# A change to a kernel

A Trainium2 kernel in raw Bass. Each change is traced through the code before it is run; then its result is given, and at the end why.

## The inputs

From the reference program:

~~~python
kernel_name = 'mk_xattn_ffn_d1_seqx_r4_42dba7'
~~~

The reference program's inputs, by name, type and shape:

~~~text
x: float32 [4, 512, 512]
ctx_2048: float32 [4, 512, 512]
L0_xattn_q_w: float32 [512, 2048]
L0_xattn_q_b: float32 [2048]
L0_xattn_k_w: float32 [512, 2048]
L0_xattn_k_b: float32 [2048]
L0_xattn_v_w: float32 [512, 2048]
L0_xattn_v_b: float32 [2048]
L0_xattn_ki_w: float32 [512, 2048]
L0_xattn_ki_b: float32 [2048]
L0_xattn_vi_w: float32 [512, 2048]
L0_xattn_vi_b: float32 [2048]
L0_xattn_o_w: float32 [2048, 512]
L0_xattn_o_b: float32 [512]
L0_xattn_nq_s: float32 [2048]
L0_xattn_nkt_s: float32 [2048]
L0_xattn_nki_s: float32 [2048]
L0_ffn_w1: float32 [1408, 512]
L0_ffn_w2: float32 [512, 1408]
L0_ffn_w3: float32 [1408, 512]
~~~

## The kernel

This version passes the check below. Parts that the changes do not touch are left out, as marked.

~~~python
from contextlib import ExitStack
import concourse.bass as bass
from concourse import mybir
ALU = mybir.AluOpType
ACT = mybir.ActivationFunctionType
F32 = mybir.dt.float32
F16 = mybir.dt.float16
BF16 = mybir.dt.bfloat16
U32 = mybir.dt.uint32
AX = mybir.AxisListType
RMAX = bass.bass_isa.ReduceOp.max
RADD = bass.bass_isa.ReduceOp.add
P = 128
NB, S, D = 4, 512, 512
H, DH = 16, 128
INNER = H * DH
N_IMG = 257
NT = S // P
NK = D // P
NC = 4
HC = H // NC
F = 1408
NF = F // P
FCH = [(0, 512), (512, 512), (1024, 384)]
# ... lines 25 to 27 left out
SP_ = 4096.0
# ... lines 29 to 34 left out
def build(nc, x, ctx_in, q_w, q_b, k_w, k_b, v_w, v_b, ki_w, ki_b, vi_w, vi_b, o_w, o_b,
          nq_s, nkt_s, nki_s, w1, w2, w3, out):
    ctx = ExitStack()
    with ctx:
        def sb(name, shape, dt):
            return ctx.enter_context(nc.sbuf_tensor(name, shape, dt))
        def pb(name, shape, dt=F32):
            return ctx.enter_context(nc.psum_tensor(name, shape, dt))
        def sem(name):
            return ctx.enter_context(nc.semaphore(name))
        v_last = nc.dram_tensor("v_last", [NB, INNER], F32).ap()
        w_split = nc.dram_tensor("w_split", [6, NC, P, 2, NK * 512], F16).ap()
        ffn_t = nc.dram_tensor("ffn_t", [3, P, NK * F], BF16).ap()
        x_mid = nc.dram_tensor("x_mid", [NB - 1, P, NT, D], F32).ap()
        qt = sb("qt", [P, 2, H, S], F16)
        kt = sb("kt", [P, 2, H, S], F16)
        vt = sb("vt", [P, 2, NT, INNER], F16)
        wa = sb("wa", [P, 2, 2, NK, 512], F16)
        wb = sb("wb", [P, 2, 2, NK, 512], F16)
        xc = sb("xc", [P, 2, 2, NK, S], F16)
        xt = xc[:, 0]
        ct = xc[:, 1]
# ... lines 57 to 64 stand in the diff
        vlast = wide[0:NB, :, :].rearrange("p c n -> p (c n)")
        xres = sb("xres", [P, NT, D], F32)
        acc_q = sb("acc_q", [P, 512], F32)
        acc_k = sb("acc_k", [P, 512], F32)
# ... lines 69 to 71 left out
        ident = sb("ident", [P, P], F32)
# ... lines 73 to 76 left out
        par = sb("par", [P, 8, H], F32)
        bvo = sb("bvo", [P, H], F32)
        clf = sb("clf", [P, NK * NB], F32)
        clt = sb("clt", [P, 2, NK * NB], F16)
# ... lines 81 to 90 left out
        avec = sb("avec", [P, 3, H], F32)
        bvec = sb("bvec", [P, 3, H], F32)
        bvs = sb("bvs", [P, 2, H], F16)
# ... lines 94 to 100 left out
        fmx = sb("fmx", [P, 6], F32)
        ffac = sb("ffac", [P, 3, TILES], F32)
        fhs = sb("fhs", [P, 2], F32)
        smax = sb("smax", [P, 8, 2], F32)
# ... lines 105 to 115 stand in the diff
        wtr = wb[:, :, :, :, :].rearrange("p s a k n -> p (s a k n)").bitcast(BF16)[:, 0:NK * F]
        cl_rows = otmp[0:NB, :]
        fw = kt[:, :, :, :].rearrange("p a h s -> p (a h s)").bitcast(BF16)
        xall = vt[:, :, :, :].rearrange("p a t n -> p (a t n)").bitcast(F32).rearrange("p (t n) -> p t n", t=TILES)
# ... lines 120 to 130 left out
        f_x = buf[:, 0, :]
        f_xr = buf[:, 1, :]
        f_xq = buf[:, 2, 0:256].bitcast(BF16)
        f_xqt = buf[:, 2, 256:512].bitcast(BF16)
# ... lines 135 to 138 left out
        f_hqt = carve(F, BF16)
        f_y = carve(512, F32)
        f_d = otmp[:, :]
# ... lines 142 to 148 stand in the diff
        s_qstage = [sem(f"q_w_chunk{c}_loaded") for c in range(NC)]
        s_raw32 = [sem(f"raw_chunk{i}_loaded") for i in range(7)]
        s_par = sem("parameter_rows_loaded")
# ... lines 152 to 159 left out
        s_wlo = sem("weight_low_made")
# ... lines 161 to 177 left out
        s_ilo = sem("inputs_low_made")
# ... lines 179 to 184 left out
        s_qkl = sem("qk_low_made")
        s_acc = sem("squares_summed")
# ... lines 187 to 191 left out
        s_vls = sem("v_of_last_image_keys_stored")
# ... lines 193 to 197 left out
        s_vlo = sem("v_low_made")
        s_smm = sem("scores_multiplied")
        s_rdy = sem("maxima_negated")
# ... lines 201 to 210 stand in the diff
        s_op = sem("output_multiplied")
        s_of = sem("o_w_chunk_in_wa_used")
        s_xob = sem("x_plus_bias_made")
        s_res = sem("residual_made")
# ... lines 215 to 254 left out
        def rwait(eng, s, value):
            eng.wait_ge(s, value)
            eng.nop(nofuse=True)
# ... lines 258 to 264 left out
        SPLITS = [[(WQ, 0, 0), (WQ, 1, 1)], [(WQ, 2, 0), (WKI, 0, 2)], [(WQ, 3, 1), (WKI, 1, 3)],
# ... lines 266 to 270 left out
        ORDER = [e for group in SPLITS for e in group]
# ... lines 272 to 277 left out
        def source(n):
            w, c, _ = ORDER[n]
# ... lines 280 to 282 left out
            return raw[RAW_OF[r]], s_raw32[RAW_OF[r]], 16 * RAW_OF[:r + 1].count(RAW_OF[r])
        def numbered(step):
            n0 = sum(len(g) for g in SPLITS[:step])
            return [(n0 + i,) + e for i, e in enumerate(SPLITS[step])]
        def made(w, c):
            return [e[:2] for e in ORDER].index((w, c)) + 1
        def slot_of(slot):
            return (wa, wb)[slot // 2][:, slot % 2]
        def chunks(eng, first, c0, c1):
            if first:
                yield from range(c0, c1)
            else:
                with eng.Fori(c0, c1) as c:
                    yield c
        def slots(eng, first):
            for cc in chunks(eng, first, 0, 2):
                for j in range(2):
                    yield cc, j
        CR8, CR4, CR3, CR2, CR1 = 8, 4, 3, 2, 1
        LCH_VAR, LCH_CS, LCH_PER = 9, 13, 18
        CH_SC, CH_RQ, CH_RK, CH_PER = 30, 31, 32, 46
# ... lines 304 to 311 stand in the diff
            gg, qq = g - (1 if q < lag else 0) - (1 if q + SLOTS < lag else 0), (q - lag) % SLOTS
            if isinstance(g, int) and not 0 <= gg < TURNS:
                return None
            return gg, qq
        def pipeline(eng, slot):
            for g in (0, 1):
                for q in range(SLOTS):
                    slot(g, q)
            with eng.Fori(2, TURNS) as g:
                for q in range(SLOTS):
                    slot(g, q)
            for g in (TURNS, TURNS + 1):
                for q in range(SLOTS):
                    slot(g, q)
        def batches(eng, batch):
            batch(0, True, False)
            with eng.Fori(1, NB - 1) as b:
                batch(b, False, False)
            batch(NB - 1, False, True)
        def inside(t):
            return not isinstance(t, int) or 0 <= t < TILES
# ... lines 333 to 339 left out
        def t_is(t, n):
            return isinstance(t, int) and t == n
# ... lines 342 to 347 left out
        def _(sp):
            for v in range(8):
                sp.dma_start(par_rows[v * H:(v + 1) * H, :],
                             par_dram[v].rearrange("(h d) -> h d", h=H)).then_inc(s_par, 16)
            sp.dma_start(cl_rows, ctx_in[:, N_IMG - 1, :]).then_inc(s_clr, 16)
# ... lines 353 to 392 left out
            def first_batch():
                for n, (w, c, slot) in enumerate(ORDER):
                    sp.wait_ge(s_wlo, n + 1)
# ... lines 396 to 402 left out
                    if (w, c) == (WV, 1):
                        sp.wait_ge(s_qkl, 32 + CR4)
                        sp.wait_ge(s_acc, 32 + CR4)
                        load_inputs(1)
                for slot in range(4):
                    sp.wait_ge(s_wst[slot], 16 * [e[2] for e in ORDER].count(slot))
                sp.wait_ge(s_tst, 16 * 3)
# ... lines 410 to 415 stand in the diff
                  .then_inc(s_mid, 16)
# ... lines 417 to 422 stand in the diff
                        sp.wait_ge(s_of, 2 * b + c - 1)
                    else:
                        sp.wait_ge(s_qk, b * 32 + (c - 1) * HC)
# ... lines 426 to 428 left out
                sp.wait_ge(s_op, 4 * b + CR4)
                rwait(sp, s_mid, 16 * b + CR1)
# ... lines 431 to 439 left out
                for c in range(NC):
# ... lines 441 to 446 left out
                    if c == 1 and not last:
                        sp.wait_ge(s_qkl, b * 32 + 32 + CR4)
                        rwait(sp, s_acc, b * 32 + 32 + CR4)
                        load_inputs(b + 1)
                    if c == 2:
                        rwait(sp, s_bch, b * CH_PER + CH_PER)
                        sp.dma_start(vlast[0:1, :], v_last[bass.ds(b, 1), :]).then_inc(s_vll, 16)
# ... lines 454 to 459 stand in the diff
            sp.wait_ge(s_vlo, 16 * NB + CR4)
            sp.dma_start(x_first, x_mid_b[:, 0]).then_inc(s_xfirst, 16)
            sp.wait_ge(s_raw, NB * 64 + CR4)
            sp.dma_start(w1t, ffn_t[0, :, :]).then_inc(s_fw[0], 16)
            sp.dma_start(w3t, ffn_t[1, :, :]).then_inc(s_fw[1], 16)
            sp.wait_ge(s_pv, NB * H + CR2)
            sp.dma_start(xall_b[:, 0], x_mid_b[:, 0]).then_inc(s_xall[0], 16)
            sp.dma_start(xall_b[:, 1:NB - 1], x_mid_b[:, 1:NB - 1]).then_inc(s_xall[1], 16)
            sp.wait_ge(s_op, 4 * NB + CR4)
            sp.dma_start(w2t, ffn_t[2, :, :]).then_inc(s_fw[2], 16)
            sp.wait_ge(s_lnm, 8 * NB)
            sp.dma_start(xall_b[:, NB - 1], xres[:, :, :]).then_inc(s_xall[2], 16)
            with sp.Fori(0, TILES) as t:
                rwait(sp, s_fy, t + 1 + CR1)
# ... lines 474 to 476 left out
        def _(pool):
            pool.memset(ident[:, :], 0.0).then_inc(s_const, 1)
# ... lines 479 to 481 left out
            pool.affine_select(out=ident[:, :], in_=ident[:, :], compare_op=ALU.not_equal, fill=1.0, base=0,
                               pattern=[[-1, P]], channel_multiplier=1).then_inc(s_const, 1)
            pool.wait_ge(s_const, 3)
            pool.tensor_copy(identb[:, :], ident[:, :]).then_inc(s_identb, 1)
# ... lines 486 to 491 stand in the diff
                    pool.partition_all_reduce(amx[:, w:w + 1], mx[:, w:w + 1], P, RADD).then_inc(s_amx, 1)
            def context_max(b):
                rwait(pool, s_cmx, b + 1)
                pool.partition_all_reduce(amx[:, 17:18], mx[:, 17:18], P, RMAX).then_inc(s_camx, 1)
            def batch(b, first, last):
                for ph, dst in ((0, qt), (1, kt)):
                    with pool.Fori(0, NC) as c:
# ... lines 499 to 502 left out
                if not last:
                    context_max(b + 1)
                def add_bias():
                    rwait(pool, s_xres, 16 * b + 16)
                    for t in range(NT):
                        pool.tensor_tensor(xres[:, t, :], xres[:, t, :], obb[:, :], ALU.add).then_inc(s_xob, 1)
                if not first:
                    add_bias()
                def slot(g, q):
                    at = tile_at(g, q, LAG_MAX)
                    if at:
                        gg, qq = at
                        rwait(pool, s_raw, b * 64 + gg * SLOTS + qq + 1 + CR4)
                        pool.tensor_scalar(snmax[:, qq, :], smax[:, qq, :], -1.0, None, ALU.mult).then_inc(s_rdy, 1)
# ... lines 517 to 526 stand in the diff
                    pool.wait_ge(s_obb, 16 + 2)
                    add_bias()
            context_max(0)
            pool.wait_ge(s_clm, 1)
# ... lines 531 to 534 left out
            def x_quant(t):
                rwait(pool, s_fa, (t + 1) * FA_PER)
                rwait(pool, s_fxq, t + CR1)
                pool.tensor_scalar(f_xr, f_x, fhs[:, 0:1], MAGIC, ALU.mult, ALU.add).then_inc(s_fxr, 1)
                rwait(pool, s_fxr, t * 2 + 1 + CR1)
                pool.tensor_scalar(f_xr, f_xr, MAGIC + 127.0, MAGIC - 128.0, ALU.min, ALU.max).then_inc(s_fxr, 1)
                rwait(pool, s_fxr, t * 2 + 2 + CR1)
                rwait(pool, s_fxe, t + CR1)
                pool.tensor_scalar(f_xq, f_xr, MAGIC, None, ALU.subtract).then_inc(s_fxq, 1)
            def final(t):
                rwait(pool, s_fyr, t + 1 + CR1)
                rwait(pool, s_fout, 16 * t + CR1)
                pool.tensor_tensor(f_y, f_d, xrow(t), ALU.add).then_inc(s_fy, 1)
# ... lines 548 to 556 left out
        def _(act):
            for s, n in ((s_qks, CR4), (s_fxe, CR1), (s_he, CR1), (s_hq, CR1),
                         (s_fyr, CR1)):
                act.sem_inc(s, n)
            act.wait_ge(s_identb, 2)
            m = 0
            for w in range(3):
# ... lines 564 to 571 left out
                for g, nb in enumerate(BLK):
                    act.wait_ge(s_ttr, m + 1)
                    src = bank[m % 2].bitcast(BF16)[:, 0:nb * P]
                    act.activation(wtr[:, col:col + nb * P], src, ACT.Copy).then_inc(s_tev, 1)
# ... lines 576 to 603 left out
            def batch(b, first, last):
# ... lines 605 to 609 left out
                for c in chunks(act, first, 0, NC):
                    for i in range(4):
# ... lines 612 to 614 left out
                        rwait(act, s_qkl, n + 1)
# ... lines 616 to 618 left out
                        rwait(act, s_acc, n + 1)
# ... lines 620 to 624 left out
                for c in chunks(act, first, 0, NC):
                    for i in range(4):
# ... lines 627 to 629 left out
                        rwait(act, s_qkl, n + 1)
# ... lines 631 to 635 left out
                        rwait(act, s_acc, n + 1)
# ... lines 637 to 643 left out
                if first:
                    act.wait_ge(s_wlo, made(WV, 1))
                for c in range(NC):
                    if first:
# ... lines 648 to 650 left out
                        act.activation(vlast[:, c * 512:(c + 1) * 512], bank[4][0:NB, :], ACT.Identity,
                                       scale=csc[0:NB, 2:3]).then_inc(s_vle, 1)
# ... lines 653 to 663 left out
                    if c >= 2:
                        if not first:
                            act.wait_ge(s_vll, 16 * b)
                        rwait(act, s_vlo, b * 16 + c * 4 + 3 + CR4)
# ... lines 668 to 676 left out
                if not last:
# ... lines 678 to 680 left out
                def slot(g, q):
                    at = tile_at(g, q, LAG_EXP)
                    if at:
                        gg, qq = at
                        n = b * 64 + gg * SLOTS + qq
                        act.wait_ge(s_rdy, n + 1)
                        act.activation(buf[:, qq, 0:N_IMG], buf[:, qq, 0:N_IMG], ACT.Exp,
# ... lines 688 to 705 stand in the diff
                        rwait(act, s_pv, b * H + h + 1 + CR2)
                        act.activation(head(qt, 0, h), o_bank[at[1] // NT], ACT.Copy, scale=sc[:, 7:8])\
                           .then_inc(s_ohi, 1)
                    if last and t_is(g, TURNS) and q == FFN_SLOT:
# ... lines 710 to 712 left out
            def ffn_root(part):
                act.wait_ge(s_lnf, part * LNF_STEPS + 1)
                act.activation(lnf[:, 1, LN_PARTS[part]], lnf[:, 0, LN_PARTS[part]], ACT.Sqrt).then_inc(s_fsq, 1)
# ... lines 716 to 721 stand in the diff
            def x_norm(t):
                if not t_is(t, 0):
                    rwait(act, s_fxr, 2 * t)
                src = x_first[:, t, :] if isinstance(t, int) and t < 3 else xrow(t)
                act.activation(f_x, src, ACT.Identity, scale=lnf[:, 1, bass.ds(t, 1)],
                               bias=lnf[:, 4, bass.ds(t, 1)]).then_inc(s_fxn, 1)
            def x_evac(t):
                act.wait_ge(s_fxt, t + 1)
                act.activation(f_xqt, bank[0].bitcast(BF16)[:, 0:512], ACT.Copy).then_inc(s_fxe, 1)
            def silu(t, f):
                c0, n = FCH[f]
                act.wait_ge(s_gu, t * 3 + f + 1)
                rwait(act, s_h, t * 3 + f + 1)
                act.activation(f_sg[:, c0:c0 + n], bank[1 + 2 * (f % 2)][:, 0:n], ACT.Silu,
                               scale=ffac[:, 0, bass.ds(t, 1)]).then_inc(s_sil, 1)
            def h_quant(t):
                act.wait_ge(s_hr, t * 2 + 2 + CR1)
                act.activation(f_hq, f_h2, ACT.Identity, bias=unmagic[:, 0:1]).then_inc(s_hq, 1)
            def h_evac(t):
                for u, (c0, n) in enumerate(((0, 1024), (1024, F - 1024))):
                    act.wait_ge(s_ht, t * 2 + u + 1)
                    act.activation(f_hqt[:, c0:c0 + n], bank[5 + u].bitcast(BF16)[:, 0:n], ACT.Copy)\
                       .then_inc(s_he, 1)
            def down_scaled(t):
                act.wait_ge(s_y, t + 1)
                rwait(act, s_fy, t + CR1)
                act.activation(f_d, bank[7], ACT.Copy, scale=ffac[:, 2, bass.ds(t, 1)]).then_inc(s_fyr, 1)
# ... lines 749 to 751 left out
            def body(t):
# ... lines 753 to 765 left out
                if t_is(t, 0):
                    ffn_root(1)
                    act.wait_ge(s_xall[0], 16)
                if t_is(t, 1):
# ... lines 770 to 777 left out
        def _(dve):
            n_ch = [0]
            def step(ins):
# ... lines 781 to 788 stand in the diff
                kind, w = ITEMS[n]
                st = stage[n % 3]
                dve.wait_ge(s_stage[n % 3], 16 * (n // 3 + 1))
# ... lines 792 to 796 left out
                dve.tensor_reduce(mx[:, w:w + 1], st, AX.X, ALU.add, apply_absolute_value=True).then_inc(s_mx, 1)
# ... lines 798 to 800 left out
                step(dve.tensor_scalar(st, st, isc[:, w:w + 1], MAGIC, ALU.mult, ALU.add))
# ... lines 802 to 804 left out
            step(dve.tensor_copy(clf[:, :], bank[4][:, 0:NK * NB]))
# ... lines 806 to 816 left out
            def chain(s, per, t):
                m = [0]
                def link(ins, wait=True):
                    m[0] += 1
                    ins.then_inc(s, 1)
# ... lines 822 to 832 left out
            def layernorm(b):
# ... lines 834 to 853 left out
                for t in range(NT):
                    dve.tensor_scalar(bufb[:, t, :], bufb[:, t, :], lnag[:, t, 0:1], lnr[:, 3, t:t + 1],
                                      ALU.subtract, ALU.mult).then_inc(s_xn, 1)
                assert m[0] == LCH_PER, m[0]
            def x_low(b):
                for k in range(NK):
                    dve.wait_ge(s_ihi, b * 8 + k + 1)
                    dve.scalar_tensor_tensor(out=xt[:, 1, k, :], in0=x_bank[k], scalar=SX, in1=xt[:, 0, k, :],
                                             op0=ALU.mult, op1=ALU.subtract).then_inc(s_ilo, 1)
            def context_low(b):
                for k in range(NK):
                    dve.wait_ge(s_ihi, b * 8 + 4 + k + 1)
                    dve.scalar_tensor_tensor(out=ct[:, 1, k, :], in0=bank[4 + k], scalar=sc[:, 0:1],
                                             in1=ct[:, 0, k, :], op0=ALU.mult, op1=ALU.subtract)\
                       .then_inc(s_ilo, 1)
            def split_low(step):
                for n, w, c, slot in numbered(step):
                    dve.wait_ge(s_whi, n + 1)
                    high, low = (slot_of(slot)[:, a].rearrange("p k n -> p (k n)") for a in range(2))
                    dve.scalar_tensor_tensor(out=low, in0=source(n)[0], scalar=sw[:, w:w + 1], in1=high,
                                             op0=ALU.mult, op1=ALU.subtract).then_inc(s_wlo, 1)
            def batch(b, first, last):
# ... lines 876 to 911 left out
                for ph, dst, acc in ((0, qt, acc_q), (1, kt, acc_k)):
                    for c in chunks(dve, first, 0, NC):
                        for i in range(4):
# ... lines 915 to 917 left out
                            dve.tensor_tensor(head(dst, 1, h), bufa[:, i, :], head(dst, 0, h), ALU.subtract)\
                               .then_inc(s_qkl, 1)
                            dve.wait_ge(s_qks, n + 1 + CR4)
                            dve.wait_ge(s_acc, n + CR4)
                            dve.tensor_tensor(acc[:, :], acc[:, :], bufb[:, i, :], ALU.add).then_inc(s_acc, 1)
                        if first:
                            split_low(1 + 4 * ph + c)
                def norms():
                    if not first:
                        dve.wait_ge(s_vls, 16)
# ... lines 928 to 954 left out
                for c in range(NC):
                    for i in range(4):
# ... lines 957 to 960 left out
                        dve.scalar_tensor_tensor(out=low, in0=bank[i], scalar=cs, in1=high,
                                                 op0=ALU.mult, op1=ALU.subtract).then_inc(s_vlo, 1)
# ... lines 963 to 968 left out
                    if c >= 2:
                        rwait(dve, s_rhi, 2 * b + c - 1)
                        high, low = (vt[0:1, a, 2, ROW_COLS[c - 2]] for a in range(2))
                        dve.scalar_tensor_tensor(out=low, in0=vlast[0:1, ROW_COLS[c - 2]], scalar=gsc[0:1, 3:4],
                                                 in1=high, op0=ALU.mult, op1=ALU.subtract).then_inc(s_rlo, 1)
# ... lines 974 to 977 left out
                if not last:
# ... lines 979 to 981 left out
                def slot(g, q):
                    at = tile_at(g, q, LAG_NORM)
                    if at:
                        gg, qq = at
                        dve.wait_ge(s_exp, b * 64 + gg * SLOTS + qq + 1)
                        dve.reciprocal(srec[:, qq, :], ssum[:, qq, :]).then_inc(s_rec, 1)
                    at = tile_at(g, q, LAG_MAX)
                    if at:
# ... lines 990 to 996 stand in the diff
                                                           scalar=-3.0e38, op0=ALU.mult, op1=ALU.max,
                                                           accum_out=smax[:, qq, k:k + 1])
                        ins.then_inc(s_raw, 1)
# ... lines 1000 to 1010 stand in the diff
                        dve.wait_ge(s_ohi, b * H + h + 1)
                        dve.scalar_tensor_tensor(out=head(qt, 1, h), in0=o_bank[at[1] // NT], scalar=sc[:, 7:8],
                                                 in1=head(qt, 0, h), op0=ALU.mult, op1=ALU.subtract)\
                           .then_inc(s_olo, 1)
                    if first and t_is(g, TURNS) and q == 0:
                        dve.wait_ge(s_obb, 16)
                        dve.wait_ge(s_obm, 1)
                        dve.scalar_tensor_tensor(out=ob_row[0:1, :], in0=bank[3][0:1, :], scalar=bsc[0:1, 2:3],
                                                 in1=ob_row[0:1, :], op0=ALU.mult, op1=ALU.add).then_inc(s_obb, 1)
                        dve.wait_ge(s_obm, 2)
                        dve.tensor_copy(obb[:, :], bank[3]).then_inc(s_obb, 1)
                    if last and t_is(g, TURNS) and q == FFN_SLOT + 1:
# ... lines 1023 to 1025 left out
                for i in range(4):
                    dve.wait_ge(s_op, b * 4 + i + 1 + CR4)
                    dve.scalar_tensor_tensor(out=xres[:, i, :], in0=s_bank[i], scalar=sc[:, 4:5],
                                             in1=xres[:, i, :], op0=ALU.mult, op1=ALU.add).then_inc(s_res, 1)
            nf = [0]
            def lf(ins):
                nf[0] += 1
                ins.then_inc(s_lnf, 1)
                dve.wait_ge(s_lnf, nf[0])
            def layernorm_factors(part):
                f = [lnf[:, k, LN_PARTS[part]] for k in range(5)]
                mean, var = lnm[:, LN_PARTS[part], 0], lnm[:, LN_PARTS[part], 1]
                dve.wait_ge(s_lnk, NB - 1 + part)
# ... lines 1039 to 1053 left out
            def residual_statistics(b):
                for i in range(4):
                    rwait(dve, s_res, b * 4 + i + 1 + CR4)
# ... lines 1057 to 1073 left out
            def hidden(t, f):
                c0, n = FCH[f]
                dve.wait_ge(s_sil, t * 3 + f + 1)
                rwait(dve, s_hr, 2 * t + CR1)
# ... lines 1078 to 1080 left out
            def hidden_max(t, f):
                c0, n = FCH[f]
                rwait(dve, s_h, t * 3 + f + 1 + CR3)
                dve.tensor_reduce(fmx[:, 2 + f:3 + f], f_h[:, c0:c0 + n], AX.X, ALU.max,
                                  apply_absolute_value=True).then_inc(s_fc, 1)
            def h_scale(t):
# ... lines 1087 to 1094 left out
                rwait(dve, s_hq, t + CR1)
                dve.tensor_scalar(f_h2, f_h, fhs[:, 1:2], MAGIC, ALU.mult, ALU.add).then_inc(s_hr, 1)
                rwait(dve, s_hr, 2 * t + 1 + CR1)
# ... lines 1098 to 1104 left out
            for c in range(NC):
                chunk, loaded, value = source(ORDER.index((WQ, c, c % 2)))
                dve.wait_ge(loaded, value)
                ins = dve.tensor_reduce(mx[:, 18 + c:19 + c], chunk, AX.X, ALU.max, apply_absolute_value=True)
# ... lines 1109 to 1140 left out
            def body(t):
# ... lines 1142 to 1158 left out
                if t_is(t, 0):
                    residual_statistics(NB - 1)
                    layernorm_factors(1)
# ... lines 1162 to 1168 stand in the diff
            pe.wait_ge(s_par, 16 * 8)
            pe.wait_ge(s_clr, 16)
            for k in range(NK):
                pe.transpose(bank[4][:, k * NB:(k + 1) * NB], cl_rows[:, k * P:(k + 1) * P], ident[0:NB, 0:NB])
            pe.transpose(bank[7][:, 0:P], par_rows[:, :], ident[:, :]).then_inc(s_part, 1)
            m = 0
            for w in range(3):
# ... lines 1176 to 1180 left out
                at = 0
                for nb in BLK:
                    if m >= 2:
                        pe.wait_ge(s_tev, m - 1)
                    for q in range(nb):
                        a, k = blocks[at + q]
                        mm = pe.transpose(bank[m % 2].bitcast(BF16)[:, q * P:(q + 1) * P],
                                          tv[:, a, k * P:(k + 1) * P], identb[:, :])
                    mm.then_inc(s_ttr, 1)
# ... lines 1190 to 1192 left out
            def triple(dst, lh, ll, rh, rl, first, last):
                pe.matmul(dst, lh, rh, start=first, stop=False)
                pe.matmul(dst, lh, rl, start=False, stop=False)
                return pe.matmul(dst, ll, rh, start=False, stop=last)
            def project(dst, lhs, rhs):
                for k in range(NK):
                    mm = triple(dst, lhs(0, k), lhs(1, k), rhs(0, k), rhs(1, k), k == 0, k == NK - 1)
                return mm
            def transpose_x(b):
                pe.wait_ge(s_xn, 4 * b + 4)
                for k in range(NK):
                    for t in range(NT):
                        mm = pe.transpose(x_bank[k][:, t * P:(t + 1) * P], bufb[:, t, k * P:(k + 1) * P],
                                          ident[:, :])
                    mm.then_inc(s_itr, 1)
            def transpose_context(b):
                pe.wait_ge(s_cmx, b + 1)
                pe.wait_ge(s_ilo, 8 * b + 4)
                for k in range(NK):
                    for t in range(NT):
                        mm = pe.transpose(bank[4 + k][:, t * P:(t + 1) * P], bufa[:, t, k * P:(k + 1) * P],
                                          ident[:, :])
                    mm.then_inc(s_itr, 1)
# ... lines 1216 to 1219 left out
            def batch(b, first, last):
                rwait(pe, s_ilo, 8 * b + 8)
                for cc, j in slots(pe, first):
                    if first:
                        pe.wait_ge(s_wlo, made(WQ, cc * 2 + j))
                    else:
                        pe.wait_ge(s_wal[j], ((b - 1) * 7 + cc + 1) * 16)
                    for i in range(HC):
                        pe.wait_ge(s_res, 4 * b + i + 1)
                        pe.wait_ge(s_qks, b * 32 + (cc * 2 + j) * 4 + i + 1)
                        mm = project(bank[i], lambda a, k: wa[:, j, a, k, i * P:(i + 1) * P],
                                     lambda a, k: xt[:, a, k, :])
                        mm.then_inc(s_qk, 1)
                for cc, j in slots(pe, first):
                    if first:
                        pe.wait_ge(s_wlo, max(made(WKI, cc * 2 + j), made(WK, cc * 2 + j)))
# ... lines 1236 to 1238 left out
                    for i in range(HC):
# ... lines 1240 to 1242 left out
                        mm = project(bank[i][:, N_IMG:S], lambda a, k: wa[:, j, a, k, i * P:(i + 1) * P],
                                     lambda a, k: ct[:, a, k, N_IMG:S])
                        mm.then_inc(s_qk, 1)
                pe.wait_ge(s_acc, b * 32 + 16 + CR4)
                for i in range(NT):
                    mm = pe.matmul(bank[5][:, i:i + 1], acc_q[:, i * P:(i + 1) * P], ones[:, 0:1],
                                   start=True, stop=True)
                mm.then_inc(s_ssq, 1)
                for c in range(NC):
                    cc, j = c // 2, c % 2
                    if first:
                        pe.wait_ge(s_wlo, max(made(WVI, c), made(WV, c)))
# ... lines 1255 to 1263 left out
                    for i in range(4):
                        if c == 0:
                            pe.wait_ge(s_qks, b * 32 + 28 + i + 1 + CR4)
                        pe.wait_ge(s_vlo, b * 16 + c * 4 + i + 1)
                        w = wa if i in (2, 3) else wb
                        mm = project(bank[i], lambda a, k: ct[:, a, k, i * P:(i + 1) * P],
                                     lambda a, k: w[:, j, a, k, :])
                        mm.then_inc(s_v, 1)
# ... lines 1272 to 1276 left out
                    if c == 0:
                        pe.wait_ge(s_acc, b * 32 + 32 + CR4)
                        pe.matmul(bank[7], ones[:, :], acc_k[:, :], start=True, stop=True).then_inc(s_ssq, 1)
                if not last:
                    transpose_context(b + 1)
                rwait(pe, s_vlo, b * 16 + 16 + CR4)
                def bias_row():
                    pe.wait_ge(s_ch, BVS_STEPS)
                    for h in range(H):
                        w = (wa, wb)[h // (2 * HC)][:, h // HC % 2]
                        mm = triple(bank[3][0:1, :], bvs[:, 0, h:h + 1], bvs[:, 1, h:h + 1], w[:, 0, h % HC, :],
                                    w[:, 1, h % HC, :], h == 0, h == H - 1)
                    mm.then_inc(s_obm, 1)
# ... lines 1290 to 1293 left out
                def slot(g, q):
                    at = tile_at(g, q, 0)
                    if at:
                        i, n, h = q % NT, b * 64 + g * SLOTS + q, g * 2 + q // NT
                        rwait(pe, s_raw, n + 1)
# ... lines 1299 to 1327 stand in the diff
                    if isinstance(g, int) and g == TURNS and q < 7:
                        if q == 0:
                            for j in range(2):
                                if first:
                                    pe.wait_ge(s_wlo, len(ORDER))
# ... lines 1333 to 1335 left out
                            pe.wait_ge(s_raw, b * 64 + 64 + CR4)
                        pe.wait_ge(s_olo, b * H + 2 * q + 2 + CR2)
                        if first and q == 0:
                            bias_row()
                        for i in range(NT):
                            if first and q == 0 and i == 3:
                                bias_spread()
                            for h in (2 * q, 2 * q + 1):
                                mm = output_tile(h, i, h == 0, False)
                        if 2 * q + 2 in (HC, 2 * HC):
                            mm.then_inc(s_of, 1)
                pipeline(pe, slot)
                for h in (H - 2, H - 1):
                    pe.wait_ge(s_olo, b * H + h + 1 + CR2)
                    for i in range(NT):
                        mm = output_tile(h, i, False, h == H - 1)
                        if h == H - 1:
                            mm.then_inc(s_op, 1)
# ... lines 1354 to 1359 left out
            pe.wait_ge(s_res, 4 * (NB - 1) + 1 + CR4)
            def x_turn(t):
                pe.wait_ge(s_fxq, t + 1 + CR1)
                pe.wait_ge(s_fxe, t + CR1)
                for k in range(NK):
                    mm = pe.transpose(bank[0].bitcast(BF16)[:, k * P:(k + 1) * P], f_xq[:, k * P:(k + 1) * P],
                                      identb[:, :])
                mm.then_inc(s_fxt, 1)
            def gate_up(t):
                pe.wait_ge(s_fxe, t + 1 + CR1)
                for f, (c0, n) in enumerate(FCH):
                    pe.wait_ge(s_h, t * 3 + f // 2 + CR3)
                    for u, w in enumerate((w1t, w3t)):
                        for k in range(NK):
                            mm = pe.matmul(bank[1 + u + 2 * (f % 2)][:, 0:n], f_xqt[:, k * P:(k + 1) * P],
                                           w[:, k * F + c0:k * F + c0 + n], start=(k == 0), stop=(k == NK - 1))
                    mm.then_inc(s_gu, 1)
            def h_turn(t):
                pe.wait_ge(s_hq, t + 1 + CR1)
                pe.wait_ge(s_he, 2 * t + CR1)
                for u, (k0, k1) in enumerate(((0, 8), (8, NF))):
                    for k in range(k0, k1):
                        mm = pe.transpose(bank[5 + u].bitcast(BF16)[:, (k - k0) * P:(k - k0 + 1) * P],
                                          f_hq[:, k * P:(k + 1) * P], identb[:, :])
                    mm.then_inc(s_ht, 1)
            def down(t):
                pe.wait_ge(s_fw[2], 16)
                pe.wait_ge(s_he, 2 * t + 2 + CR1)
                pe.wait_ge(s_fyr, t + CR1)
                for k in range(NF):
                    mm = pe.matmul(bank[7], f_hqt[:, k * P:(k + 1) * P], w2t[:, k * D:(k + 1) * D],
                                   start=(k == 0), stop=(k == NF - 1))
                mm.then_inc(s_y, 1)
# ... lines 1393 to 1402 left out
            pe.wait_ge(s_res, 4 * NB + CR4)
# ... lines 1404 to 1419 left out
    for i, (shape, dtype) in enumerate(_OUTS):
# ... lines 1421 to 1425 left out
~~~

## The check

Each version is built for the chip and then run in the instruction-level simulator with its race detector on. The run must end, and the outputs must be finite and agree with the reference within bounds. A version can fail by a data race, a semaphore race, a deadlock, NaN or inf, wrong values, a read of memory that it has not written, or a refusal by the build. The simulator fills memory that was never written with NaN and refuses most reads of bytes that still belong to an earlier tile. The race detector takes semaphore waits and drains, with what follows from them, as order. Queue order serves between TensorE's matmuls and transposes, except in the row-tile case below; on another engine it does not order a compute instruction's write after an earlier compute instruction's read, whatever the distance. It also counts as data races, when nothing orders them, two engines on one PSUM bank and 32-partition quadrant, reads included; two matmuls from different row tiles of one tiling mode into one bank and quadrant; and two Pool instructions in which different Q7 cores both read or both write the same 16 partitions, the cores being counted from each operand's start partition. A wait on an engine's compute instruction covers its earlier compute instructions. Most reads of SBUF or PSUM bytes last written under another tensor's name are refused, padding included.

## Change 1, to the kernel above

~~~diff
--- before.py
+++ after.py
@@ -57,8 +57,7 @@
         buf = sb("buf", [P, 8, 512], F32)
         bufa = buf[:, 0:4, :]
         bufb = buf[:, 4:8, :]
-        pth = sb("pth", [P, 2, NT, S], F16)
-        ptl = sb("ptl", [P, 2, NT, S], F16)
+        pt = sb("pt", [P, 2, 2 * NT, S], F16)
         wide = sb("wide", [P, 4, 512], F32)
         otmp = wide[:, 0, :]
         rtmp = wide[:, 1:4, :]
@@ -105,11 +104,12 @@
         snmax = sb("snmax", [P, 8, 2], F32)
         ssum = sb("ssum", [P, 8, 2], F32)
         srec = sb("srec", [P, 8, 2], F32)
+        srp = sb("srp", [P, 8, 2], F32)
         stage = [qt[:, :, :, :].bitcast(F32).rearrange("p a h s -> p (a h s)"),
                  kt[:, :, :, :].bitcast(F32).rearrange("p a h s -> p (a h s)"),
                  vt[:, :, :, :].bitcast(F32).rearrange("p a t n -> p (a t n)")]
-        raw = [pth[:, :, :, :].bitcast(F32).rearrange("p a t s -> p (a t s)"),
-               ptl[:, :, :, :].bitcast(F32).rearrange("p a t s -> p (a t s)")]
+        raw = [pt[:, a].rearrange("p t s -> p (t s)").bitcast(F32) for a in range(2)]
+        p16 = wide[:, :, :].bitcast(F16)
         raw += [stage[2][:, c * 2048:(c + 1) * 2048] for c in range(NC)]
         raw.append(xres[:, :, :].rearrange("p t n -> p (t n)"))
         tern = wa[:, :, :, :, :].rearrange("p s a k n -> p (s a k n)").bitcast(BF16)[:, 0:NK * F]
@@ -142,7 +142,7 @@
         psum = pb("psum", [P, 8, 512])
         bank = [psum[:, i, :] for i in range(8)]
         x_bank = [bank[5], bank[6], bank[7], bank[4]]
-        s_bank, t_bank, o_bank = bank[0:4], bank[4:6], bank[6:8]
+        s_bank, o_bank = bank[0:4], bank[6:8]
         s_const = sem("constants_made")
         s_identb = sem("bf16_identity_made")
         s_stage = [sem(f"stage{i}_loaded") for i in range(3)]
@@ -201,10 +201,9 @@
         s_raw = sem("maxima_made")
         s_exp = sem("exponentials_made")
         s_rec = sem("sums_inverted")
-        s_pn = sem("probabilities_normalised")
-        s_tmm = sem("probabilities_transposed")
-        s_pth = sem("pt_high_made")
-        s_ptl = sem("pt_low_made")
+        s_pn = sem("probabilities_high_made")
+        s_plo = sem("probabilities_low_made")
+        s_pt = [sem(f"probabilities_of_slot{q}_transposed") for q in range(8)]
         s_pv = sem("values_multiplied")
         s_ohi = sem("o_high_made")
         s_olo = sem("o_low_made")
@@ -304,8 +303,9 @@
         FA_PER, FC_PER, LNF_STEPS = 4, 7, 7
         SLOTS = 2 * NT
         TURNS = H // 2
-        LAG_MAX, LAG_EXP, LAG_NORM, LAG_T, LAG_LOW = 1, 3, 4, 6, 7
-        LAG_PV, LAG_O, LAG_OLOW = 11, 14, 15
+        LAG_MAX, LAG_EXP, LAG_NORM, LAG_LOW = 1, 3, 4, 6
+        LAG_PV, LAG_O, LAG_OLOW = 12, 15, 16
+        P_SLOTS = 4
         FFN_SLOT = 6
         PV_TILES = [(0, 1), (2,), (3,)]
         def tile_at(g, q, lag):
@@ -410,6 +410,15 @@
                 sp.wait_ge(s_vle, NC)
                 sp.dma_start(v_last, vlast).then_inc(s_vls, 16)
                 sp.wait_ge(s_vls, 16)
+            def transpose_probabilities(b):
+                with sp.Fori(0, TURNS) as g:
+                    for qq in range(SLOTS):
+                        par_, i = qq // NT, qq % NT
+                        if i == 0:
+                            rwait(sp, s_pv, b * H + g * 2 + par_ + 1)
+                        rwait(sp, s_plo, b * 64 + g * SLOTS + qq + 1 + CR8)
+                        sp.dma_start_transpose(pt[:, par_, :, i * P:(i + 1) * P], p16[:, qq % P_SLOTS, :])\
+                          .then_inc(s_pt[qq], 16)
             def store_mid(b):
                 rwait(sp, s_lnm, 8 * b + 8)
                 sp.dma_start(x_mid[bass.ds(b, 1)].rearrange("b p t n -> (b p) t n"), xres[:, :, :])\
@@ -417,6 +426,7 @@
             def batch(b, first, last):
                 if first:
                     first_batch()
+                    transpose_probabilities(b)
                     return
                 for c in range(NC):
                     if c < 2:
@@ -454,6 +464,7 @@
                 for c in range(NC):
                     sp.wait_ge(s_v, b * 16 + (c % 2 + 3) * 4)
                     load((wa if c < 2 else wb)[:, c % 2], (s_wal if c < 2 else s_wbl)[c % 2], WO, c)
+                transpose_probabilities(b)
             batches(sp, batch)
             xall_b = xall.rearrange("p (b t) n -> p b t n", b=NB)
             x_mid_b = x_mid.rearrange("b p t n -> p b t n")
@@ -486,6 +497,8 @@
             for s, n in ((s_mid, CR1), (s_fout, CR1), (s_fxr, CR1), (s_fxq, CR1),
                          (s_fy, CR1)):
                 pool.sem_inc(s, n)
+            for s in s_pt:
+                pool.sem_inc(s, CR1)
             for n, (kind, w) in enumerate(ITEMS):
                 if kind == "f":
                     pool.wait_ge(s_mx, n + 2)
@@ -517,10 +530,15 @@
                     at = tile_at(g, q, LAG_NORM)
                     if at:
                         gg, qq = at
+                        sl, turn = qq % P_SLOTS, b * TURNS + gg
+                        if first and t_is(g, 0) and qq == 0:
+                            pool.wait_ge(s_vls, 16)
+                        rwait(pool, s_pt[(qq + P_SLOTS) % SLOTS], (turn + qq // P_SLOTS) * 16 + CR1)
                         rwait(pool, s_rec, b * 64 + gg * SLOTS + qq + 1)
-                        pool.tensor_scalar(buf[:, qq, 0:N_IMG], buf[:, qq, 0:N_IMG], srec[:, qq, 0:1], SP_,
+                        pool.tensor_scalar(srp[:, qq, :], srec[:, qq, :], SP_, 0.0, ALU.mult, ALU.add)
+                        pool.tensor_scalar(p16[:, sl, 0:N_IMG], buf[:, qq, 0:N_IMG], srec[:, qq, 0:1], SP_,
                                            ALU.mult, ALU.mult)
-                        pool.tensor_scalar(buf[:, qq, N_IMG:S], buf[:, qq, N_IMG:S], srec[:, qq, 1:2], SP_,
+                        pool.tensor_scalar(p16[:, sl, N_IMG:S], buf[:, qq, N_IMG:S], srec[:, qq, 1:2], SP_,
                                            ALU.mult, ALU.mult).then_inc(s_pn, 1)
                 pipeline(pool, slot)
                 if first:
@@ -688,18 +706,6 @@
                                        bias=snmax[:, qq, 0:1], accum_out=ssum[:, qq, 0:1])
                         act.activation(buf[:, qq, N_IMG:S], buf[:, qq, N_IMG:S], ACT.Exp,
                                        bias=snmax[:, qq, 1:2], accum_out=ssum[:, qq, 1:2]).then_inc(s_exp, 1)
-                    at = tile_at(g, q, LAG_T)
-                    if at:
-                        gg, qq = at
-                        i, n = qq % NT, b * 64 + gg * SLOTS + qq
-                        if first and t_is(g, 0) and qq == 0:
-                            act.wait_ge(s_wlo, len(ORDER))
-                        act.wait_ge(s_tmm, n + 1 + CR8)
-                        if i == 0:
-                            act.wait_ge(s_pv, b * H + gg * 2 + qq // NT + 1)
-                        act.activation(pth[:, qq // NT, :, i * P:(i + 1) * P],
-                                       t_bank[i % 2].rearrange("p (j s) -> p j s", j=NT), ACT.Copy)\
-                           .then_inc(s_pth, 1)
                     at = tile_at(g, q, LAG_O)
                     if at and at[1] % NT == 0:
                         h = at[0] * 2 + at[1] // NT
@@ -716,6 +722,7 @@
             def ffn_start():
                 ffn_root(0)
                 act.wait_ge(s_lnf, LNF_STEPS)
+                act.wait_ge(s_plo, NB * 64 + CR8)
                 act.wait_ge(s_xfirst, 16)
                 for t in range(3):
                     x_norm(t)
@@ -781,8 +788,7 @@
                 n_ch[0] += 1
                 ins.then_inc(s_ch, 1)
                 dve.wait_ge(s_ch, n_ch[0])
-            for s, n in ((s_qkl, CR4), (s_acc, CR4), (s_vlo, CR4), (s_raw, CR4), (s_olo, CR2), (s_ptl, CR2),
-                         (s_res, CR4),
+            for s, n in ((s_qkl, CR4), (s_acc, CR4), (s_vlo, CR4), (s_raw, CR4), (s_olo, CR2), (s_res, CR4), (s_plo, CR8),
                          (s_h, CR3), (s_hr, CR1)):
                 dve.sem_inc(s, n)
             def item(n):
@@ -990,7 +996,7 @@
                         gg, qq = at
                         i, n = qq % NT, b * 64 + gg * SLOTS + qq
                         dve.wait_ge(s_smm, n + 1)
-                        rwait(dve, s_tmm, n + 1)
+                        rwait(dve, s_plo, n + 1)
                         for k, (c0, c1) in enumerate(((0, N_IMG), (N_IMG, S))):
                             ins = dve.tensor_tensor_reduce(out=buf[:, qq, c0:c1], in0=s_bank[i][:, c0:c1],
                                                            in1=rkb[:, c0:c1], scale=rq[:, 2, i:i + 1],
@@ -1000,11 +1006,13 @@
                     at = tile_at(g, q, LAG_LOW)
                     if at:
                         gg, qq = at
-                        i, n = qq % NT, b * 64 + gg * SLOTS + qq
-                        dve.wait_ge(s_pth, n + 1)
-                        dve.tensor_tensor(ptl[:, qq // NT, :, i * P:(i + 1) * P],
-                                          t_bank[i % 2].rearrange("p (j s) -> p j s", j=NT),
-                                          pth[:, qq // NT, :, i * P:(i + 1) * P], ALU.subtract).then_inc(s_ptl, 1)
+                        sl, n = qq % P_SLOTS, b * 64 + gg * SLOTS + qq
+                        rwait(dve, s_pn, n + 1)
+                        for k, (c0, c1) in enumerate(((0, N_IMG), (N_IMG, S))):
+                            ins = dve.scalar_tensor_tensor(out=p16[:, sl, S + c0:S + c1], in0=buf[:, qq, c0:c1],
+                                                           scalar=srp[:, qq, k:k + 1], in1=p16[:, sl, c0:c1],
+                                                           op0=ALU.mult, op1=ALU.subtract)
+                        ins.then_inc(s_plo, 1)
                     at = tile_at(g, q, LAG_OLOW)
                     if at and at[1] % NT == 0:
                         h = at[0] * 2 + at[1] // NT
@@ -1162,7 +1170,7 @@
             ffn_tiles(dve, body)
         @block.tensor
         def _(pe):
-            for s, n in ((s_tmm, CR8), (s_pv, CR2), (s_op, CR4)):
+            for s, n in ((s_pv, CR2), (s_op, CR4)):
                 pe.sem_inc(s, n)
             pe.wait_ge(s_const, 3)
             pe.wait_ge(s_identb, 2)
@@ -1299,29 +1307,20 @@
                         query = lambda a: one(qt[:, a, bass.ds(h, 1), i * P:(i + 1) * P])
                         triple(s_bank[i], query(0), query(1), head(kt, 0, h), head(kt, 1, h), True, True)\
                             .then_inc(s_smm, 1)
-                    at = tile_at(g, q, LAG_T)
-                    if at:
-                        gg, qq = at
-                        i, n = qq % NT, b * 64 + gg * SLOTS + qq
-                        if isinstance(g, int) and g == 0 and qq == 0 and not last:
-                            pe.wait_ge(s_ilo, 8 * b + 16)
-                        pe.wait_ge(s_pn, n + 1)
-                        pe.wait_ge(s_ptl, n + 1)
-                        for j in range(NT):
-                            mm = pe.transpose(t_bank[i % 2][:, j * P:(j + 1) * P], buf[:, qq, j * P:(j + 1) * P],
-                                              ident[:, :])
-                        mm.then_inc(s_tmm, 1)
                     at = tile_at(g, q, LAG_PV)
                     if t_is(g, 1) and q == LAG_PV - SLOTS:
                         rwait(pe, s_rlo, 2 * b + 2)
+                        if not last:
+                            rwait(pe, s_ilo, 8 * b + 16)
                     if at and at[1] % NT < len(PV_TILES):
                         tiles, par_, h = PV_TILES[at[1] % NT], at[1] // NT, at[0] * 2 + at[1] // NT
                         if tiles[0] == 0:
-                            pe.wait_ge(s_ptl, (b * H + h) * 4 + 4 + CR2)
+                            for i in range(NT):
+                                rwait(pe, s_pt[par_ * NT + i], (b * TURNS + at[0] + 1) * 16 + CR1)
                             rwait(pe, s_olo, b * H + h + 1)
                         for j in tiles:
                             v = lambda a: vt[:, a, j, bass.ds(h * DH, DH)]
-                            mm = triple(o_bank[par_], v(0), v(1), pth[:, par_, j, :], ptl[:, par_, j, :],
+                            mm = triple(o_bank[par_], v(0), v(1), pt[:, par_, j, :], pt[:, par_, NT + j, :],
                                         j == 0, j == NT - 1)
                         if tiles[-1] == NT - 1:
                             mm.then_inc(s_pv, 1)
~~~

### Trace

1. Hunks in order.
- `pth`/`ptl` become `pt` [P,2,8,512] F16.
- `srp` is added. `raw[0:2]` become the halves of `pt`. `p16` is `wide` read as F16, [P,4,1024].
- `t_bank` (banks 4, 5) goes.
- Semaphores `s_tmm`, `s_pth`, `s_ptl` go; `s_plo` and eight `s_pt` come.
- Lags: LOW 6, PV 12, O 15, OLOW 16; `P_SLOTS` 4.
- SP gains `transpose_probabilities`, called at the end of every batch.
- Pool seeds `s_pt` with 1, writes `srp` and the high half of `p16`.
- ACT loses the PSUM copy, and `ffn_start` gains a wait on `s_plo`.
- DVE seeds `s_plo` with 8, gates maxima on it, and makes the low half.
- PE loses its transposes; the `s_ilo` wait moves to turn 1, q 4; PV reads `pt`.

2. Sizes. `pt` is 2·8·512·2 = 16 KiB, as `pth` plus `ptl` were. Each raw half is 4096 F16 = 2048 F32, as before. `p16` has 2048 bytes per slot, four slots, exactly `wide`. Growth is `srp`, 64 bytes; the full total cannot be formed from the printed lines. The semaphore count rises by six.

3. Layout. The source `p16[:, sl, :]` is [128 queries, 1024]: columns 0..511 high, 512..1023 low. The destination `pt[:, par_, :, i*P:(i+1)*P]` is [128, 8, 128], so block j holds keys of block j against the queries of tile i. PV reads `pt[:, par_, j, :]` and `pt[:, par_, NT + j, :]`, high and low of the same key block. Columns [0,257), [257,512) and both again plus 512 are all written, so no part of a slot is unwritten.

4. Is the DMA transpose legal? The Trainium skill's DMA page asks for HWDGE, 2-byte dtype, an SBUF destination, partitions in a multiple of 16 and 32-byte alignment. It is issued from SP, F16, 128 partitions, with offsets in multiples of 256 and 2048 bytes. Only the SP queue transposes in the printed lines, so the two-stream corruption has no second stream. The page does not say which destination shapes the builder takes; some risk stays.

5. Values. High is fp16(buf·srec·4096). Low is buf·(srec·4096) − high. The factor is a power of two, so both products round alike. A probability is at most 1, so 4096 fits F16. `scalar_tensor_tensor` takes a [P,1] F32 pointer and SBUF inputs both starting at partition 0. Legal.

6. `p16` slot reuse. Tile n uses slot n%4, and the earlier tile is n−4. For qq 0, turn 0, Pool waits `s_pt[4]` ≥ 1, met by the seed. For qq 4, turn 0, it waits `s_pt[0]` ≥ 17, the full DMA of tile 0. For qq 0, turn 1, it waits `s_pt[4]` ≥ 17, tile 4. For turn 31, qq 7: `s_pt[3]` ≥ 513, the last tile 3. DVE writes the low half only after `s_pn` n+1, which carries Pool's wait. SP reads after `s_plo` n+1+8, which carries `s_pn`. Closed by `(turn + qq // P_SLOTS) * 16 + CR1`.

7. Can a later DMA's partial increments meet one of these waits? `s_pt[0]` next rises with tile 8, issued after `s_plo` of tile 8, after Pool passed the wait at tile 4. PE's wait for head 0 is also before it, because SP waits `s_pv` for head h−2. With seed 2, value h+1 means heads through h−2 are done. One DMA per semaphore is in flight.

8. `wide` has other users. In the first batch `vlast` is stored by DMA, and Pool waits `s_vls` 16. The reads of `vlast` by ACT and DVE precede DVE's first reciprocal: `s_rhi` is waited by DVE, and Pool waits `s_rec`. For b ≥ 1 the `vlast` load is under SP's `s_op` wait of the previous batch; `s_op` follows PV, and PV waited every `s_pt`. `f_d` in the FFN comes after that too. Uses of `otmp`/`rtmp` and `ob_row` in lines left out cannot be checked.

9. The removed `act.wait_ge(s_wlo, len(ORDER))` protected raw weights in `pth`. Now SP writes `pt`. SP runs `for n ... sp.wait_ge(s_wlo, n + 1)` through all of ORDER in `first_batch` before the transposes are issued. Closed by that loop.

10. `buf` reuse. Maxima for n wait `s_plo` ≥ n+1, that is tile n−8 done with seed 8. The low step is the last reader, and Pool's reads precede it by `s_pn`. `srp[qq]` is rewritten by Pool at n+8 behind raw n+8, hence behind low n. `x_norm` overwrites slot 0 after `s_plo` 256+8, all 256 tiles. Next-batch writes by ACT follow PE's `s_res` wait, behind every low step.

11. Banks 6 and 7. Context and x transposes of the next batch use banks 4–7 and finish with `s_ilo` 8b+16. The first PV is at g 1, q 4: (4−12)%8 = 0 and gg = 0, and `LAG_PV - SLOTS` = 4 is that very slot. No PE write touches banks 4–7 before it now.

12. Deadlock, by slot time T. DVE's low at T needs Pool T−2, which needs the transpose of tile T−10. At worst that needs PV of the head starting at tile T−18, done by PE at T−4. PE at T−4 needs raw of tile T−8, from DVE T−7. PV of a head starting at X runs at X+12..X+14, needs low X+3 (DVE X+9) and olow X−8 (DVE X+8). ACT's O is at X+15, DVE's olow at X+16 behind it. Each of these edges points back.

13. The tail. At g 8, q 6 PE needs olow 13: first tile 52, DVE T 68, ACT T 67, PE T 66. PE T is 70, fine. At g 8, q 0 raw 64 comes from DVE T 64, whose later olow 12 needs only PE T 62. The last olow, head 15, is at T 76 = g 9, q 4, inside the pipeline. gg for lag 16 is g−2, and 9−2 = 7 is in range.

14. `ffn_start` on ACT is at T 70; its `s_plo` wait needs DVE T 69. SP's `x_first` load now sits behind all the transposes, which need head 13's PV at T 66 and low 63 at T 69. Head 14's O is now at T 71, after `ffn_start`. DVE's block at T 71 comes before its olow 14 at T 72, so it does not need that O. DVE's lines 1023 to 1025 are left out, but head 15's O stood after `ffn_start` already.

15. Pool operands start at partition 0, so each core stays on its own 16 partitions. `s_pn` sits on the last of three Pool instructions and covers the first two, `srp` included.

16. Weighing. No fault was found. What is left open is the builder's view of the 3-D transpose destination, and uses of `wide` in lines left out. The riskiest new access is the SP transpose reading `p16` in `wide`; it is closed by Pool's wait on `s_pt[(qq + P_SLOTS) % SLOTS]` and SP's wait on `s_plo`. The forecast is that the version passes.

Verdict before the run: it passes the check (chance of passing: 77 in 100).

### Result

The version passed the check. It also gave the right result on a Trainium2 chip.

## Why change 1 passed

A near version failed with a data race:

~~~text
RaceCondition: Single-core race (core 0)
WRITE(buf) without proper synchronization with prior op READ(buf) which is DVE instruction #294, but this WRITE is only synchronized with DVE instructions through #293.
Prior Instruction I-4650 : DVE TensorScalarPtr out=[dt.float16@wide_set+512:[[4096, 128], [1, 257]]] in=[dt.float32@buf_set:[[4096, 128], [1, 257]], dt.float32@srp_set:[[16, 128], [1, 1]], dt.float16@wide_set:[[4096, 128], [1, 257]]] op0=AluOpType.mult reverse0=False op1=AluOpType.subtract reverse1=False apply_transpose=False is_tensor_scalar_addr=False is_scalar_tensor_tensor=True is_tensor_tensor_scan=False negate_second_output=False 
[cut]
~~~

From that version to this one:

~~~diff
--- before.py
+++ after.py
@@ -298,5 +298,5 @@
                 for j in range(2):
                     yield cc, j
-        CR4, CR3, CR2, CR1 = 4, 3, 2, 1
+        CR8, CR4, CR3, CR2, CR1 = 8, 4, 3, 2, 1
         LCH_VAR, LCH_CS, LCH_PER = 9, 13, 18
         CH_SC, CH_RQ, CH_RK, CH_PER = 30, 31, 32, 46
@@ -417,5 +417,5 @@
                         if i == 0:
                             rwait(sp, s_pv, b * H + g * 2 + par_ + 1)
-                        rwait(sp, s_plo, b * 64 + g * SLOTS + qq + 1)
+                        rwait(sp, s_plo, b * 64 + g * SLOTS + qq + 1 + CR8)
                         sp.dma_start_transpose(pt[:, par_, :, i * P:(i + 1) * P], p16[:, qq % P_SLOTS, :])\
                           .then_inc(s_pt[qq], 16)
@@ -723,5 +723,5 @@
                 ffn_root(0)
                 act.wait_ge(s_lnf, LNF_STEPS)
-                act.wait_ge(s_plo, NB * 64)
+                act.wait_ge(s_plo, NB * 64 + CR8)
                 act.wait_ge(s_xfirst, 16)
                 for t in range(3):
@@ -789,5 +789,5 @@
                 ins.then_inc(s_ch, 1)
                 dve.wait_ge(s_ch, n_ch[0])
-            for s, n in ((s_qkl, CR4), (s_acc, CR4), (s_vlo, CR4), (s_raw, CR4), (s_olo, CR2), (s_res, CR4),
+            for s, n in ((s_qkl, CR4), (s_acc, CR4), (s_vlo, CR4), (s_raw, CR4), (s_olo, CR2), (s_res, CR4), (s_plo, CR8),
                          (s_h, CR3), (s_hr, CR1)):
                 dve.sem_inc(s, n)
@@ -996,5 +996,6 @@
                         gg, qq = at
                         i, n = qq % NT, b * 64 + gg * SLOTS + qq
-                        rwait(dve, s_smm, n + 1)
+                        dve.wait_ge(s_smm, n + 1)
+                        rwait(dve, s_plo, n + 1)
                         for k, (c0, c1) in enumerate(((0, N_IMG), (N_IMG, S))):
                             ins = dve.tensor_tensor_reduce(out=buf[:, qq, c0:c1], in0=s_bank[i][:, c0:c1],
~~~

The easiest break is the reuse of `buf`. The maxima of tile n write slot `qq`, which the low step of tile n−8 read last. Both run on DVE, and by the stated check, queue order there does not order a write after an earlier read.

The old kernel had `rwait(dve, s_tmm, n + 1)` with seed 8: the PE transposes, the slot's last readers, were done through n−8. With them gone, `rwait(dve, s_plo, n + 1)` and the `CR8` seed do that work. They demand n−7 low steps, tiles 0 to n−8.

The near version had only `rwait(dve, s_smm, n + 1)` there. Its message names the reader, the `scalar_tensor_tensor` on slot 0 (`I-4650`, DVE #294), but not the writer, which is likely `tensor_tensor_reduce` of tile 8. In slot 9 the reciprocal first waits `s_exp` of tile 5. That reaches back to `s_raw` of tile 5, made in slot 6 just before the low step of tile 0, which fits "through #293".

Another new reuse, `p16`, is kept by Pool's wait on `s_pt[(qq + P_SLOTS) % SLOTS]`: tile n−4's DMA has its full 16.

The trace in hindsight. The forecast was right, and by the right cause. Step 10 decided it: "that is tile n−8 done with seed 8" recounts correctly. Step 6's values 1, 17, 17 and 513 and step 13's slots also hold.

Step 11 is false as worded: "No PE write touches banks 4–7 before it now". `transpose_context(b + 1)` writes `bank[4 + k]` before the pipeline. The sums of squares write `bank[5]` and `bank[7]` before it too. What holds is that the pipeline's own slots before the first PV write none of these banks, and that the `s_ilo` wait covers the next batch's transposes.

Step 12 left out the new edge, maxima at T on the low step at T−3; it points back too.

The result settles step 4's doubt about the 3-D transpose destination, for the build and on the chip. Steps 2, 8 and 14 rested partly on lines left out.

To carry over. When a change removes the instruction whose semaphore guarded a reused buffer, find the slot's new last reader and check that waits or drains, with what follows from them, order the next writer behind that reader, each wait with the right seed, even when both run on DVE.
